# A change to a kernel

A Trainium2 kernel in Tile. Each change is traced through the code before it is run; then its result is given, and at the end why.

## The inputs

From the reference program:

~~~python
kernel_name = 'mk_flamingo_gated_d2_seqx_r4_0fbf85'
~~~

The reference program's inputs, by name, type and shape:

~~~text
x: float32 [4, 512, 256]
ctx_1024: float32 [4, 512, 256]
g_xattn: float32 [2]
g_ffn: float32 [2]
L0_xattn_Wq: float32 [256, 256]
L0_xattn_bq: float32 [256]
L0_xattn_Wk: float32 [256, 256]
L0_xattn_bk: float32 [256]
L0_xattn_Wv: float32 [256, 256]
L0_xattn_bv: float32 [256]
L0_xattn_Wo: float32 [256, 256]
L0_xattn_bo: float32 [256]
L0_ffn_W1: float32 [1024, 256]
L0_ffn_b1: float32 [1024]
L0_ffn_W2: float32 [256, 1024]
L0_ffn_b2: float32 [256]
L1_xattn_Wq: float32 [256, 256]
L1_xattn_Wk: float32 [256, 256]
L1_xattn_Wv: float32 [256, 256]
L1_ffn_W_router: float32 [256, 4]
L1_ffn_W1: float32 [4, 256, 1024]
L1_ffn_b1: float32 [4, 1024]
L1_ffn_Wo: float32 [1024, 256]
L1_ffn_bo: float32 [256]
L1_ffn_ln_gamma: float32 [256]
L1_ffn_ln_beta: float32 [256]
~~~

## The kernel

This version passes the check below. Parts that the changes do not touch are left out, as marked.

~~~python
from contextlib import ExitStack
import numpy as np
import concourse.bass as bass
import concourse.tile as tile
from concourse import mybir
from concourse.bass import ts
# ... lines 7 to 12 stand in the diff
PSUM = bass.MemoryType.PSUM
ET = mybir.EngineType
P = 128
B, S, D = 4, 512, 256
H, DK = 16, 16
NT = S // P
NC = D // P
HG = 4
HP = 32
VW = DK + 1
FF, NF = 1024, 8
# ... lines 24 to 29 stand in the diff
def flamingo_kernel(ctx: ExitStack, tc: tile.TileContext, t: dict, out: bass.AP):
    nc = tc.nc
    ctx.enter_context(
# ... lines 33 to 39 stand in the diff
    def bank_psum(name):
        return ps.tile([P, 512], F32, tag="bank", name=name)
    x = [const.tile([P, NT, D], F32, tag=f"x{b}", name=f"x{b}") for b in range(B)]
    cT = [const.tile([P, NC, S], F32, tag=f"cT{b}", name=f"cT{b}") for b in range(B)]
    def load_batch(b):
        nc.sync.dma_start(out=x[b], in_=t["x"][b].rearrange("(n p) d -> p n d", p=P))
        nc.scalar.dma_start(out=cT[b], in_=t["ctxT"][b].rearrange("(c p) s -> p c s", p=P))
    def load_attn(layer):
        got = []
        for src in ("wq", "wk", "wv"):
            w = const.tile([P, NC, D], F32, tag=f"{src}{layer}", name=f"{src}{layer}")
            nc.sync.dma_start(out=w, in_=t[f"{src}{layer}"].rearrange("(c p) f -> p c f", p=P))
            got.append(w)
        return got
    load_batch(0)
    attn_w = [load_attn(0)]
    qkb = const.tile([P, 2, NC], F32, tag="qkb", name="qkb")
    nc.scalar.dma_start(out=qkb, in_=t["qkb"].rearrange("r p t -> p r t"))
    half = const.tile([P, 2], F32, tag="half", name="half")
    nc.scalar.dma_start(out=half, in_=t["half"])
    ext = const.tile([P, 2, 2, NT], F32, tag="ext", name="ext")
    nc.scalar.dma_start(out=ext, in_=t["ext"])
    rows = const.tile([P, 6, D], F32, tag="rows", name="rows")
    nc.scalar.dma_start(out=rows, in_=t["rows"].partition_broadcast(P))
    bv0, bo0, b20, bo1, gam1, bet1 = (rows[:, i, :] for i in range(6))
    gates = const.tile([P, 4], F32, tag="gates", name="gates")
    nc.scalar.dma_start(out=gates, in_=t["gates"].partition_broadcast(P))
    wo0 = const.tile([P, NC, D], F32, tag="wo0", name="wo0")
    nc.scalar.dma_start(out=wo0, in_=t["wo0"].rearrange("(c p) f -> p c f", p=P))
    b10 = const.tile([P, NF], F32, tag="b10", name="b10")
# ... lines 70 to 96 stand in the diff
    tg = const.tile([P, 4], F32, tag="tg", name="tg")
    nc.scalar.activation(tg, gates, AF.Tanh)
    gx0, gx1, gf0, gf1 = (tg[:, i : i + 1] for i in range(4))
    dec = const.tile([P, P], F32, tag="dec", name="dec")
    nc.gpsimd.iota(
        dec, pattern=[[1, P]], base=0, channel_multiplier=-1, allow_small_or_imprecise_dtypes=True
    )
    nc.scalar.activation(dec, dec, AF.Abs)
    nc.scalar.activation(dec, dec, AF.Exp, scale=-DECAY)
    for row, g in ((bo0, gx0), (b20, gf0), (gam1, gf1), (bet1, gf1)):
        nc.vector.tensor_scalar_mul(row, row, g)
    att = tc.tile_pool(name="att", bufs=2)
    act = att.__enter__()
    kpos = act.tile([P, S], F32, tag="p", name="kpos", bufs=5)
    nc.gpsimd.iota(
        kpos, pattern=[[1, S]], base=0, channel_multiplier=0, allow_small_or_imprecise_dtypes=True
    )
    bqk = const.tile([P, 2, NC, 2], F32, tag="bqk", name="bqk")
    for i in range(2):
        for e in range(2):
            nc.vector.tensor_scalar_mul(bqk[:, i, :, e], qkb[:, i, :], half[:, e : e + 1])
    kext = []
    for tt in range(NC):
        kext.append([])
        for e in range(2):
            kx = act.tile([P, S], F32, tag=f"kx{tt}{e}", name=f"kx{tt}{e}", bufs=1)
            beta = sml.tile([P, NT], F32, tag="beta", name=f"beta{tt}{e}")
            nc.vector.tensor_scalar(beta, ext[:, e, 1, :], bqk[:, 1, tt, e : e + 1], None, ALU.add)
            for kt in range(NT):
                nc.vector.tensor_scalar(
                    kx[:, ts(kt, P)], kpos[:, ts(kt, P)], ext[:, e, 0, kt : kt + 1],
                    beta[:, kt : kt + 1], ALU.mult, ALU.add,
                )
            kext[tt].append(kx)
    kone = const.tile([P, 2], F32, tag="kone", name="kone")
    nc.gpsimd.memset(kone, 1.0)
    nc.vector.tensor_tensor(kone, kone, half, ALU.subtract)
    VC = H * VW + HP - VW
    v_sb = []
    for i in range(2):
        v = act.tile([P, NT, VC + 1], F32, tag=f"v{i}", name=f"v{i}", bufs=1)
        nc.gpsimd.memset(v, 0.0)
        vh = v[:, :, 0 : H * VW].rearrange("p n (h w) -> p n h w", w=VW)
        for n in range(NT):
            nc.gpsimd.memset(vh[:, n, :, DK : DK + 1], 1.0)
        v_sb.append((v, vh))
    tok = sml.tile([P, NT], F32, tag="tokpos", name="tokpos", bufs=1)
    nc.gpsimd.iota(
        tok, pattern=[[-P, NT]], base=0, channel_multiplier=-1, allow_small_or_imprecise_dtypes=True
    )
    m_sb = []
    for layer in range(2):
        m_sb.append([])
        for e in range(2):
            m = act.tile([P, NT, HG, HP], F32, tag=f"m{layer}{e}", name=f"m{layer}{e}", bufs=1)
            nc.gpsimd.memset(m, 0.0)
            if layer == 0:
                for n in range(NT):
                    r = SPARE[e] + 1 + n
                    nc.gpsimd.memset(m[:, n, :, r : r + 1], -1.0)
                    nc.vector.tensor_copy(
                        m[:, n, :, r + NT : r + NT + 1],
                        tok[:, n : n + 1].unsqueeze(1).to_broadcast([P, HG, 1]),
                    )
            m_sb[layer].append(m)
    def quantize(flat, name):
        thr = sml.tile([P, 2], F32, tag="qthr", name=f"qthr_{name}")
        part = sml.tile([P, 1], F32, tag="qpart", name=f"qpart_{name}")
        def total():
            nc.vector.tensor_reduce(part, flat, AX.X, ALU.add, apply_absolute_value=True)
        def limits():
            tot = bank_psum(f"qtot_{name}")
            nc.tensor.matmul(tot[:, 0:1], lhsT=ones, rhs=part, start=True, stop=True)
            mean = sml.tile([P, 1], F32, tag="qmean", name=f"qmean_{name}")
            nc.vector.tensor_scalar(mean, tot[:, 0:1], 1.0 / (D * FF), 1e-5, ALU.mult, ALU.add)
            nc.vector.tensor_scalar(thr[:, 0:1], mean, 0.5, None, ALU.mult)
            nc.vector.tensor_scalar(thr[:, 1:2], mean, -0.5, None, ALU.mult)
# ... lines 174 to 199 stand in the diff
            )
    def transposed(src, dst, c, name):
        pt = bank_psum(f"pt_{name}{c}")
        for n in range(NT):
            nc.tensor.transpose(pt[:, ts(n, P)], src[:, n, ts(c, P)], ident)
        nc.scalar.copy(dst[:, c, :], pt)
    def residual(b, n2, aT, chunks, w, g, name):
        py = []
        def half_of(i):
            def run():
                if i == 0:
                    py.append(bank_psum(f"py_{name}{n2}").rearrange("p (i d) -> p i d", i=2))
                n = 2 * n2 + i
                for c in range(chunks):
                    nc.tensor.matmul(
                        py[0][:, i, :], lhsT=aT[:, c, ts(n, P)], rhs=w[:, c, :],
                        start=(c == 0), stop=(c == chunks - 1),
                    )
                if i == 1:
                    xs = x[b][:, 2 * n2 : 2 * n2 + 2, :]
                    nc.vector.scalar_tensor_tensor(xs, py[0], g, xs, ALU.mult, ALU.add)
            return run
        return [half_of(0), half_of(1)]
    groups = [(layer, b, g // 2, g % 2) for layer in range(2) for b in range(B) for g in range(4)]
    xTs, qs, ks, q2s, pos, os_ = {}, {}, {}, {}, {}, {}
    ps_exp = {}
    def prepare(layer, b):
        nm = f"a{layer}_{b}"
        st = {}
        def norm():
            st["xn"] = act.tile([P, NT, D], F32, tag="xn", name=f"xn_{nm}", bufs=2)
            layernorm(x[b], st["xn"], 1e-5, nm)
        def turn(c):
            def run():
                if c == 0:
                    xTs[layer, b] = act.tile([P, NC, S], F32, tag="xT", name=f"xT_{nm}", bufs=3)
                transposed(st["xn"], xTs[layer, b], c, nm)
            return run
        def values(n2):
            def run():
                wv = attn_w[layer][2]
                vh = v_sb[b % 2][1]
                pv = bank_psum(f"pv{nm}{n2}").rearrange("p (i d) -> p i d", i=2)
                for i in range(2):
                    n = 2 * n2 + i
                    for c in range(NC):
                        nc.tensor.matmul(
                            pv[:, i, :], lhsT=cT[b][:, c, ts(n, P)], rhs=wv[:, c, :],
                            start=(c == 0), stop=(c == NC - 1),
                        )
                for i in range(2):
                    to = vh[:, 2 * n2 + i, :, 0:DK]
                    of = pv[:, i, :].rearrange("p (h d) -> p h d", d=DK)
                    if layer == 0:
                        nc.vector.tensor_tensor(to, of, bv0.rearrange("p (h d) -> p h d", d=DK), ALU.add)
                    else:
                        nc.scalar.activation(to, of, AF.Relu)
            return run
        return [norm, turn(0), turn(1), values(0), values(1)]
    def project(layer, b, tt):
        nm = f"{layer}_{b}{tt}"
        wq, wk, _ = attn_w[layer]
        def product(w, src, name):
            pp = bank_psum(f"{name}{nm}")
            for c in range(NC):
                nc.tensor.matmul(
                    pp, lhsT=w[:, c, ts(tt, P)], rhs=src[:, c, :], start=(c == 0), stop=(c == NC - 1)
                )
            return pp
        def queries():
            pq = product(wq, xTs[layer, b], "pq")
            for e in range(2):
                q = act.tile([P, S], F32, tag="q", name=f"q{nm}{e}", bufs=4)
                if layer == 0:
                    nc.scalar.activation(
                        q, pq, AF.Identity, bias=bqk[:, 0, tt, e : e + 1], scale=half[:, e : e + 1]
# ... lines 276 to 279 left out
        def keys():
            pk = product(wk, cT[b], "pk")
            for e in range(2):
                k = act.tile([P, S], F32, tag="k", name=f"k{nm}{e}", bufs=5)
                if layer == 0:
                    nc.vector.scalar_tensor_tensor(
                        k, pk, half[:, e : e + 1], kext[tt][e], ALU.mult, ALU.add
                    )
                else:
                    nc.scalar.activation(
                        k, pk, AF.Relu, bias=kone[:, e : e + 1], scale=half[:, e : e + 1]
# ... lines 291 to 293 left out
    def score(out_, lhs, rhs, i, n):
        r = slice(i * HP, (i + 1) * HP)
        nc.tensor.matmul(out_, lhsT=lhs[r, ts(n, P)], rhs=rhs[r, :], start=True, stop=True)
    def maxima(v, i):
        g = groups[v // NT]
        n = v % NT
        pm = bank_psum(f"pm{v}{i}")
        score(pm, qs[g], ks[g], i, n)
        m = m_sb[g[0]][g[3]]
        nc.vector.tensor_reduce(m[:, n, i, SPARE[g[3]] : SPARE[g[3]] + 1], pm, AX.X, ALU.max)
    def shift(s):
        g = groups[s]
        m = m_sb[g[0]][g[3]]
        pm = bank_psum(f"pmT{s}")
        for n in range(NT):
            nc.tensor.transpose(pm[:, ts(n, P)], m[:, n].rearrange("p h w -> p (h w)"), ident)
        q2 = act.tile([P, S], F32, tag="q2", name=f"q2_{s}", bufs=2)
        nc.vector.tensor_tensor(q2, qs[g], pm, ALU.subtract)
        q2s[g] = q2
    def weights(u, pair):
        g = groups[u // NT]
        kt = u % NT
        p = act.tile([P, 2, S], F32, tag="p", name=f"p{u}{pair}", bufs=5)
        banks = []
        for i in range(2):
            psc = bank_psum(f"psc{u}{pair}{i}")
# ... lines 320 to 323 left out
        if g[0] == 0:
            d = p[:, :, ts(kt, P)]
            nc.gpsimd.tensor_tensor(d, d, dec.unsqueeze(1).to_broadcast([P, 2, P]), ALU.mult)
        ps_exp[u, pair] = p
    def weighted(u):
        layer, b, tt, e = groups[u // NT]
        kt = u % NT
        if kt == 0:
            pos[u // NT] = pso.tile([P, S], F32, tag="po", name=f"po{u // NT}")
# ... lines 333 to 339 left out
    def finish(s):
        layer, b, tt, e = groups[s]
        st = {}
        def keep():
            st["oT"] = act.tile([P, S], F32, tag="oT", name=f"oT{s}", bufs=2)
            nc.scalar.copy(st["oT"], pos[s])
        def divide():
            pn = bank_psum(f"pn{s}")
            for n in range(NT):
                nc.tensor.transpose(pn[:, ts(n, P)], st["oT"][:, ts(n, P)], ident)
            pn = pn.rearrange("p (n h w) -> p n h w", h=HG, w=HP)
            rec = sml.tile([P, NT, HG], F32, tag="rec", name=f"rec{s}")
            nc.vector.reciprocal(rec, pn[:, :, :, DK])
            if layer == 1:
                nc.vector.tensor_scalar_mul(rec, rec, gx1)
            if (tt, e) == (0, 0):
                os_[layer, b] = act.tile([P, NT, D], F32, tag="o", name=f"o{layer}_{b}", bufs=2)
            ov = os_[layer, b].rearrange("p n (t i e d) -> p n t i e d", t=NC, i=HG, e=2)
            nc.vector.tensor_tensor(
                ov[:, :, tt, :, e, :], pn[:, :, :, 0:DK],
                rec.unsqueeze(3).to_broadcast([P, NT, HG, DK]), ALU.mult,
            )
            if layer == 1 and (tt, e) == (1, 1):
                nc.gpsimd.tensor_tensor(x[b], x[b], os_[layer, b], ALU.add)
        return keep, divide
    def ffn0(b):
        st = {}
        def turn_o(c):
            def run():
                if c == 0:
                    st["oT"] = act.tile([P, NC, S], F32, tag="xT", name=f"oTT{b}", bufs=3)
                    nc.gpsimd.tensor_tensor(
                        x[b], x[b], bo0.unsqueeze(1).to_broadcast([P, NT, D]), ALU.add
                    )
                transposed(os_[0, b], st["oT"], c, f"o{b}")
            return run
        def late(k, n2, *args):
            def run():
                if (args[-1], n2) not in st:
                    st[args[-1], n2] = residual(b, n2, st[args[0]], *args[1:])
                st[args[-1], n2][k]()
            return run
        def norm():
            st["xn"] = act.tile([P, NT, D], F32, tag="xn", name=f"xn_f0_{b}", bufs=2)
            layernorm(x[b], st["xn"], 1e-5, f"f0_{b}")
            nc.gpsimd.tensor_tensor(
                x[b], x[b], b20.unsqueeze(1).to_broadcast([P, NT, D]), ALU.add
            )
        def turn(c):
            def run():
                if c == 0:
                    st["xT"] = act.tile([P, NC, S], F32, tag="xT", name=f"xTf0_{b}", bufs=3)
                transposed(st["xn"], st["xT"], c, f"f0_{b}")
            return run
        def hidden(f):
            def run():
                if f == 0:
                    st["h"] = act.tile([P, NF, S], F32, tag="h", name=f"h{b}", bufs=1)
                ph = bank_psum(f"ph{b}{f}")
                for c in range(NC):
                    nc.tensor.matmul(
                        ph, lhsT=w1q[:, c, ts(f, P)], rhs=st["xT"][:, c, :],
                        start=(c == 0), stop=(c == NC - 1),
                    )
                nc.scalar.activation(st["h"][:, f, :], ph, AF.Relu, bias=b10[:, f : f + 1])
            return run
        nothing = lambda: None
        return [
            turn_o(0), turn_o(1),
            *(late(k, n2, "oT", NC, wo0, gx0, f"wo{b}") for n2 in range(2) for k in range(2)),
            norm, nothing, nothing, nothing,
            turn(0), turn(1),
# ... lines 412 to 417 stand in the diff
        for k, job in enumerate(jobs):
            at = int(2 * (first + (k + 0.5) * (last - first) / len(jobs)))
            places.setdefault((at // 2, at % 2), []).append(job)
    for s in range(len(groups)):
        places.setdefault((NT * s - 1, 0), []).append(lambda s=s: shift(s))
        keep, divide = finish(s)
        places.setdefault((NT * s + NT, 0), []).append(keep)
        places.setdefault((NT * s + NT + 1, 0), []).append(divide)
    for layer in range(2):
        for b in range(B):
            first = 4 * NT * (B * layer + b)
            if first:
                norm, *rest = prepare(layer, b)
                place([norm], first - 15, first - 14)
# ... lines 432 to 441 stand in the diff
        v = u + AHEAD
        for pair in range(2):
            if v < n_units:
                maxima(v, 2 * pair)
                maxima(v, 2 * pair + 1)
            if 0 <= u < n_units:
                weights(u, 1 - pair)
            if pair == 0 and 1 <= u <= n_units:
                weighted(u - 1)
# ... lines 451 to 554 stand in the diff
        o[:, SPARE[e], e, 1, :] = 1.0
        for n in range(NT):
            for kt in range(NT):
                o[:, SPARE[e] + 1 + n, e, 0, kt] = DECAY / SCALE * np.sign(n - kt)
                o[:, SPARE[e] + 1 + NT + n, e, 1, kt] = -DECAY / SCALE * np.sign(n - kt)
    return o.reshape(P, 2, 2, NT)
def _halves():
    o = np.zeros((HG, 2, DK, 2), np.float32)
    for e in range(2):
        o[:, e, :, e] = 1.0
    return o.reshape(P, 2)
def kernel(**inputs):
    import concourse.bacc as _bacc
    from concourse.bass_utils import run_bass_kernel_spmd as _run
    i = {name: np.asarray(v) for name, v in inputs.items()}
    a = {
        "x": i["x"],
        "ctxT": i["ctx_1024"].transpose(0, 2, 1),
        "wq0": i["L0_xattn_Wq"].T,
        "wk0": i["L0_xattn_Wk"].T,
        "wv0": i["L0_xattn_Wv"].T,
        "wo0": i["L0_xattn_Wo"].T,
        "wq1": i["L1_xattn_Wq"].T,
        "wk1": i["L1_xattn_Wk"].T,
        "wv1": i["L1_xattn_Wv"].T,
        "qkb": np.stack(
            [i["L0_xattn_bq"].reshape(NC, P).T, i["L0_xattn_bk"].reshape(NC, P).T]
        ),
        "half": _halves(),
        "ext": _extra_rows(),
        "rows": np.stack(
            [
                i["L0_xattn_bv"], i["L0_xattn_bo"], i["L0_ffn_b2"],
                i["L1_ffn_bo"], i["L1_ffn_ln_gamma"], i["L1_ffn_ln_beta"],
            ]
        ),
        "gates": np.concatenate([i["g_xattn"], i["g_ffn"]]),
        "w10": i["L0_ffn_W1"].T,
# ... lines 593 to 600 stand in the diff
    arrays, aps = {}, {}
    for name, v in a.items():
        arrays[f"in_{name}_dram"] = np.ascontiguousarray(v)
        aps[name] = nc.dram_tensor(f"in_{name}_dram", v.shape, F32, kind="ExternalInput").ap()
    out = nc.dram_tensor("out_dram", (B, S, D), F32, kind="ExternalOutput").ap()
    with tile.TileContext(nc) as tc:
        flamingo_kernel(tc, aps, out)
    r = _run(nc, [arrays], core_ids=[0])
    return r.results[0]["out_dram"]
~~~

## The check

Each version is built for the chip and then run in the instruction-level simulator with its race detector on. The run must end, and the outputs must be finite and agree with the reference within bounds. A version can fail by a data race, a semaphore race, a deadlock, NaN or inf, wrong values, a read of memory that it has not written, or a refusal by the build. The simulator fills memory that was never written with NaN and refuses most reads of bytes that still belong to an earlier tile. Tile gives a tile its slot at its first write; tiles of one tag take their slots in the order in which the code first writes them, while other ready work may be reordered; a deadlock over slots is found when the kernel is built.

## Change 1, to the kernel above

~~~diff
--- before.py
+++ after.py
@@ -7,6 +7,7 @@
 from concourse.masks import make_identity
 from concourse._compat import with_exitstack
 F32 = mybir.dt.float32
+U32 = mybir.dt.uint32
 AF = mybir.ActivationFunctionType
 ALU = mybir.AluOpType
 AX = mybir.AxisListType
@@ -24,6 +25,9 @@
 NE = 4
 SCALE = 1.0 / np.sqrt(DK)
 DECAY = 0.1
+TT = B * NT
+T_FULL = 9
+T_ALL = TT + NE - 1
 AHEAD = 5
 SPARE = (DK, 0)
 @with_exitstack
@@ -33,7 +37,8 @@
         tc.manual_schedule(engines={ET.PE, ET.DVE, ET.Activation, ET.Pool})
     )
     const = ctx.enter_context(tc.tile_pool(name="const", bufs=1))
-    wts = ctx.enter_context(tc.tile_pool(name="wts", bufs=1))
+    wts = ctx.enter_context(tc.tile_pool(name="wts", bufs=3))
+    dram = ctx.enter_context(tc.tile_pool(name="dram", bufs=1, space=bass.MemoryType.DRAM))
     sml = ctx.enter_context(tc.tile_pool(name="sml", bufs=4))
     ps = ctx.enter_context(tc.tile_pool(name="ps", bufs=7, space=PSUM))
     pso = ctx.enter_context(tc.tile_pool(name="pso", bufs=1, space=PSUM))
@@ -70,27 +75,39 @@
     nc.scalar.dma_start(out=b10, in_=t["b10"])
     for b in range(1, B):
         load_batch(b)
-    wff = wts.tile([P, 4 * FF], F32, tag="wff", name="wff")
-    w1q = wff[:, 0 : 2 * FF].rearrange("p (c f) -> p c f", c=NC)
-    w2q = wff[:, 2 * FF : 4 * FF].rearrange("p (c f) -> p c f", c=NF)
+    def weight_place(name):
+        return wts.tile([P, NC * FF + NF], F32, tag="wff", name=name)
+    w1f, w2f = (weight_place(name)[:, 0 : NC * FF] for name in ("w1q", "w2q"))
+    w1q = w1f.rearrange("p (c f) -> p c f", c=NC)
+    w2q = w2f.rearrange("p (c f) -> p c f", c=NF)
     nc.sync.dma_start(out=w1q, in_=t["w10"].rearrange("(c p) f -> p c f", p=P))
     nc.sync.dma_start(out=w2q, in_=t["w20"].rearrange("(c p) f -> p c f", p=P))
     attn_w.append(load_attn(1))
     wr = const.tile([P, NC, NE], F32, tag="wr", name="wr")
     nc.scalar.dma_start(out=wr, in_=t["wr"].rearrange("(c p) e -> p c e", p=P))
-    b1e = const.tile([NE, FF], F32, tag="b1e", name="b1e")
-    nc.scalar.dma_start(out=b1e, in_=t["b1e"])
-    wo1 = const.tile([P, NF, D], F32, tag="wo1", name="wo1")
-    nc.sync.dma_start(out=wo1, in_=t["wo1"].rearrange("(c p) f -> p c f", p=P))
     ident = const.tile([P, P], F32, tag="ident", name="ident")
     make_identity(nc, ident)
     ones = const.tile([P, P], F32, tag="ones", name="ones")
     nc.gpsimd.memset(ones, 1.0)
     power = const.tile([P, NT], F32, tag="power", name="power")
     nc.gpsimd.memset(power, -0.5)
-    pick = const.tile([NE, NE, P], F32, tag="pick", name="pick")
-    for e in range(NE):
-        nc.vector.tensor_copy(pick[:, e, :], ident[:NE, e : e + 1].to_broadcast([NE, P]))
+    before = const.tile([P, P], F32, tag="before", name="before")
+    nc.gpsimd.memset(before, 1.0)
+    nc.gpsimd.affine_select(
+        before, before, pattern=[[1, P]], base=-1, channel_multiplier=-1,
+        compare_op=ALU.is_ge, fill=0.0,
+    )
+    def counting(shape, pattern, base, up, name):
+        c = const.tile([P, *shape], F32, tag=name, name=name)
+        nc.gpsimd.iota(
+            c, pattern=pattern, base=base, channel_multiplier=up,
+            allow_small_or_imprecise_dtypes=True,
+        )
+        return c
+    from_one = counting([P], [[1, P]], 1, 0, "from_one")
+    tiles_of = counting([TT], [[P, TT]], 0, 0, "tiles_of")
+    token = counting([TT], [[P, TT]], 1, 1, "token")
+    part = counting([1], [[0, 1]], 0, 1, "part")
     order = const.tile([P, NT, NE], F32, tag="order", name="order")
     for e in range(NE):
         nc.gpsimd.memset(order[:, :, e : e + 1], float(NE - e))
@@ -174,26 +191,30 @@
         def piece(i):
             def run():
                 w = flat[:, ts(i, 512)]
-                neg = act.tile([P, 512], F32, tag="neg", name=f"neg_{name}{i}", bufs=1)
+                neg = act.tile([P, 512], F32, tag="oT", name=f"neg_{name}{i}", bufs=2)
                 nc.vector.tensor_scalar(neg, w, thr[:, 1:2], None, ALU.is_lt)
                 nc.vector.scalar_tensor_tensor(w, w, thr[:, 0:1], neg, ALU.is_gt, ALU.subtract)
             return run
         return [total, limits, *(piece(i) for i in range(4))]
-    def layernorm(src, dst, eps, name):
-        mv = sml.tile([P, NT, 2], F32, tag="mv", name=f"mv_{name}")
-        for n in range(NT):
+    def moments(src, eps, name):
+        k = src.shape[1]
+        mv = sml.tile([P, NT, 2], F32, tag="mv", name=f"mv_{name}")[:, 0:k, :]
+        for n in range(k):
             st = sml.tile([P, 6], F32, tag="st", name=f"st_{name}{n}")
             nc.vector.bn_stats(st, src[:, n, :])
             nc.vector.bn_aggr(mv[:, n, :], st)
-        var = sml.tile([P, NT], F32, tag="var", name=f"var_{name}")
+        var = sml.tile([P, NT], F32, tag="var", name=f"var_{name}")[:, 0:k]
         nc.gpsimd.tensor_scalar(var, mv[:, :, 1], eps, None, ALU.add)
-        rstd = sml.tile([P, NT], F32, tag="rstd", name=f"rstd_{name}")
-        nc.gpsimd.tensor_tensor(rstd, var, power, ALU.pow)
-        fix = sml.tile([P, NT], F32, tag="fix", name=f"fix_{name}")
+        rstd = sml.tile([P, NT], F32, tag="rstd", name=f"rstd_{name}")[:, 0:k]
+        nc.gpsimd.tensor_tensor(rstd, var, power[:, 0:k], ALU.pow)
+        fix = sml.tile([P, NT], F32, tag="fix", name=f"fix_{name}")[:, 0:k]
         nc.gpsimd.tensor_tensor(fix, rstd, rstd, ALU.mult)
         nc.gpsimd.tensor_tensor(fix, fix, var, ALU.mult)
         nc.gpsimd.tensor_scalar(fix, fix, -0.5, 1.5, ALU.mult, ALU.add)
         nc.gpsimd.tensor_tensor(rstd, rstd, fix, ALU.mult)
+        return mv, rstd
+    def layernorm(src, dst, eps, name):
+        mv, rstd = moments(src, eps, name)
         for n in range(NT):
             nc.gpsimd.tensor_scalar(
                 dst[:, n, :], src[:, n, :], mv[:, n, 0:1], rstd[:, n : n + 1], ALU.subtract, ALU.mult
@@ -412,6 +433,176 @@
             *(hidden(f) for f in range(NF)),
             *(late(k, n2, "h", NF, w2q, gf0, f"f0{b}") for n2 in range(2) for k in range(2)),
         ]
+    rows_d = dram.tile([B * S, 2 * D], F32, tag="rows_d", name="rows_d")
+    onehot = const.tile([P, TT, NE], F32, tag="onehot", name="onehot")
+    rank = const.tile([P, TT, NE], F32, tag="rank", name="rank")
+    count = const.tile([P, TT + 1, NE], F32, tag="count", name="count")
+    nc.gpsimd.memset(count[:, 0, :], 0.0)
+    taken = const.tile([P, NE], F32, tag="taken", name="taken")
+    get = const.tile([P, T_ALL], U32, tag="get", name="get")
+    put = const.tile([P, T_ALL], U32, tag="put", name="put")
+    wrow = const.tile([P, T_ALL], U32, tag="wrow", name="wrow")
+    def route(b):
+        st = {}
+        def norm():
+            st["xn"] = act.tile([P, NT, D], F32, tag="xn", name=f"xn_f1_{b}", bufs=2)
+            layernorm(x[b], st["xn"], 1e-5, f"f1_{b}")
+            nc.gpsimd.tensor_tensor(
+                x[b], x[b], bet1.unsqueeze(1).to_broadcast([P, NT, D]), ALU.add
+            )
+            rd = rows_d[b * S : (b + 1) * S, :].rearrange("(n p) d -> p n d", p=P)
+            nc.sync.dma_start(out=rd[:, :, 0:D], in_=st["xn"])
+            nc.sync.dma_start(out=rd[:, :, D : 2 * D], in_=x[b])
+        def turn(c):
+            def run():
+                if c == 0:
+                    st["xT"] = act.tile([P, NC, S], F32, tag="xT", name=f"xTf1_{b}", bufs=3)
+                transposed(st["xn"], st["xT"], c, f"f1_{b}")
+            return run
+        def logits():
+            plg = bank_psum(f"plg{b}")[:, 0 : NT * NE].rearrange("p (n e) -> p n e", e=NE)
+            for n in range(NT):
+                for c in range(NC):
+                    nc.tensor.matmul(
+                        plg[:, n, :], lhsT=st["xT"][:, c, ts(n, P)], rhs=wr[:, c, :],
+                        start=(c == 0), stop=(c == NC - 1),
+                    )
+            top = sml.tile([P, NT], F32, tag="top", name=f"top{b}")
+            nc.vector.tensor_reduce(top, plg, AX.X, ALU.max)
+            oh = onehot[:, ts(b, NT), :]
+            nc.vector.tensor_tensor(oh, plg, top.unsqueeze(2).to_broadcast([P, NT, NE]), ALU.is_ge)
+            nc.vector.tensor_tensor(oh, oh, order, ALU.mult)
+            nc.vector.tensor_reduce(top, oh, AX.X, ALU.max)
+            nc.vector.tensor_tensor(oh, oh, top.unsqueeze(2).to_broadcast([P, NT, NE]), ALU.is_equal)
+        def ranks():
+            prk = bank_psum(f"prk{b}")[:, 0 : 2 * NT * NE].rearrange(
+                "p (i n e) -> p i n e", i=2, e=NE
+            )
+            oh = onehot[:, ts(b, NT), :]
+            for i, m in enumerate((before, ones)):
+                nc.tensor.matmul(prk[:, i], lhsT=m, rhs=oh, start=True, stop=True)
+            for n in range(NT):
+                k = b * NT + n
+                nc.vector.tensor_tensor(count[:, k + 1, :], count[:, k, :], prk[:, 1, n, :], ALU.add)
+            nc.vector.tensor_tensor(
+                rank[:, ts(b, NT), :], prk[:, 0], count[:, b * NT : (b + 1) * NT, :], ALU.add
+            )
+        return [norm, turn(0), turn(1), logits, ranks]
+    def dispatch(second):
+        tiles = (TT, T_ALL - T_FULL) if second else ((B - 1) * NT, T_FULL)
+        K, T = tiles
+        j0 = T_FULL if second else 0
+        nm = f"d{int(second)}"
+        st = {}
+        def small(shape, tag):
+            return sml.tile([P, *shape], F32, tag=f"d_{tag}", name=f"{tag}_{nm}", bufs=1)
+        def across(v, *shape):
+            return v.to_broadcast([P, *shape])
+        def lists():
+            left = small([NE], "left")
+            if second:
+                nc.vector.tensor_tensor(left, count[:, K, :], taken, ALU.subtract)
+            else:
+                nc.vector.tensor_scalar(left, count[:, K, :], float(1 - P), None, ALU.add)
+            more = small([NE, TT], "more")
+            nc.vector.tensor_tensor(
+                more, across(left.unsqueeze(2), NE, TT), across(tiles_of.unsqueeze(1), NE, TT), ALU.is_gt
+            )
+            n_of = small([NE], "n_of")
+            nc.vector.tensor_reduce(n_of, more, AX.X, ALU.add)
+            ends = small([NE + 1], "ends")
+            nc.vector.memset(ends[:, 0:1], 0.0)
+            nc.vector.tensor_scalar(n_of, n_of, float(P), None, ALU.mult)
+            for e in range(NE):
+                nc.vector.tensor_tensor(
+                    ends[:, e + 1 : e + 2], ends[:, e : e + 1], n_of[:, e : e + 1], ALU.add
+                )
+            if not second:
+                nc.vector.tensor_scalar(ends, ends, float(P * T), None, ALU.min)
+                nc.vector.tensor_tensor(taken, ends[:, 1 : NE + 1], ends[:, 0:NE], ALU.subtract)
+            first = small([NE], "first")
+            if second:
+                nc.vector.tensor_tensor(first, ends[:, 0:NE], taken, ALU.subtract)
+            else:
+                nc.vector.tensor_copy(first, ends[:, 0:NE])
+            at = small([TT, NE], "at")[:, 0:K, :]
+            nc.vector.tensor_tensor(at, rank[:, 0:K, :], across(first.unsqueeze(1), K, NE), ALU.add)
+            ok = small([TT, NE], "ok")[:, 0:K, :]
+            if second:
+                nc.vector.tensor_tensor(
+                    ok, at, across(ends[:, 0:NE].unsqueeze(1), K, NE), ALU.is_ge
+                )
+            else:
+                nc.vector.tensor_tensor(
+                    ok, at, across(ends[:, 1 : NE + 1].unsqueeze(1), K, NE), ALU.is_lt
+                )
+            nc.vector.tensor_tensor(ok, ok, onehot[:, 0:K, :], ALU.mult)
+            nc.vector.scalar_tensor_tensor(at, at, 1.0, ok, ALU.add, ALU.mult)
+            place1 = small([TT], "place1")[:, 0:K]
+            nc.vector.tensor_reduce(place1, at, AX.X, ALU.add)
+            ge = small([TT, T_ALL - T_FULL + 1], "ge")[:, 0:K, 0 : T + 1]
+            nc.vector.tensor_tensor(
+                ge, across(place1.unsqueeze(2), K, T + 1),
+                across(tiles_of[:, 0 : T + 1].unsqueeze(1), K, T + 1), ALU.is_gt,
+            )
+            tid = small([TT, T_ALL - T_FULL], "tid")[:, 0:K, 0:T]
+            nc.vector.tensor_tensor(tid, ge[:, :, 0:T], ge[:, :, 1 : T + 1], ALU.subtract)
+            nc.vector.tensor_tensor(tid, tid, across(token[:, 0:K].unsqueeze(2), K, T), ALU.mult)
+            row1 = small([TT], "row1")[:, 0:K]
+            nc.vector.tensor_reduce(row1, ge[:, :, 1 : T + 1], AX.X, ALU.add)
+            nc.vector.scalar_tensor_tensor(row1, row1, float(-P), place1, ALU.mult, ALU.add)
+            past = small([T_ALL - T_FULL, NE - 1], "past")[:, 0:T, :]
+            nc.vector.tensor_tensor(
+                past, across(tiles_of[:, 0:T].unsqueeze(2), T, NE - 1),
+                across(ends[:, 1:NE].unsqueeze(1), T, NE - 1), ALU.is_ge,
+            )
+            ex = small([T_ALL - T_FULL], "ex")[:, 0:T]
+            nc.vector.tensor_reduce(ex, past, AX.X, ALU.add)
+            nc.vector.tensor_scalar(
+                wrow[:, j0 : j0 + T], ex, float(P), part[:, 0:1], ALU.mult, ALU.add
+            )
+            st.update(tid=tid, row1=row1)
+        def gathered(k0, k1):
+            def run():
+                if k0 == 0:
+                    st["pid"] = bank_psum(f"pid_{nm}")[:, 0:T]
+                for k in range(k0, k1):
+                    sel = act.tile([P, S], F32, tag="oT", name=f"sel_{nm}{k}", bufs=2)[:, 0:P]
+                    nc.vector.tensor_scalar(
+                        sel, from_one, st["row1"][:, k : k + 1], None, ALU.is_equal
+                    )
+                    nc.tensor.matmul(
+                        st["pid"], lhsT=sel, rhs=st["tid"][:, k, :],
+                        start=(k == 0), stop=(k == K - 1),
+                    )
+                if k1 == K:
+                    nc.vector.tensor_scalar(
+                        get[:, j0 : j0 + T], st["pid"], 1.0, -1.0, ALU.max, ALU.add
+                    )
+                    none = small([T_ALL - T_FULL], "none")[:, 0:T]
+                    nc.vector.tensor_scalar(
+                        none, st["pid"], 0.0, float(2 * B * S), ALU.is_equal, ALU.mult
+                    )
+                    nc.vector.scalar_tensor_tensor(
+                        put[:, j0 : j0 + T], st["pid"], -1.0, none, ALU.add, ALU.add
+                    )
+            return run
+        return [lists, *(gathered(k, k + 4) for k in range(0, K, 4))]
+    xg, wg = {}, {}
+    def fetch(j):
+        have = (B if j >= T_FULL else B - 1) * S
+        xg[j] = wts.tile([P, 2 * D], F32, tag="xg", name=f"xg{j}", bufs=4)
+        nc.gpsimd.indirect_dma_start(
+            out=xg[j], out_offset=None, in_=rows_d[0:have, :],
+            in_offset=bass.IndirectOffsetOnAxis(ap=get[:, j : j + 1], axis=0),
+            bounds_check=have - 1, oob_is_err=False,
+        )
+        wg[j] = weight_place(f"wg{j}")
+        nc.gpsimd.indirect_dma_start(
+            out=wg[j], out_offset=None, in_=t["w1e"],
+            in_offset=bass.IndirectOffsetOnAxis(ap=wrow[:, j : j + 1], axis=0),
+            bounds_check=NE * P - 1, oob_is_err=False,
+        )
     n_units = len(groups) * NT
     places: dict[tuple[int, int], list] = {}
     def place(jobs, first, last):
@@ -432,10 +623,16 @@
                 place(rest, first - 12, first - 9)
                 place(project(layer, b, 0), first - 8, first - 6)
             place(project(layer, b, 1), first, first + 2)
-    place(quantize(wff[:, 0 : 2 * FF], "w1"), 4, 10)
-    place(quantize(wff[:, 2 * FF : 4 * FF], "w2"), 10, 16)
+    place(quantize(w1f, "w1"), 4, 10)
+    place(quantize(w2f, "w2"), 10, 16)
     for b, (first, last) in enumerate(((18, 42), (42, 62), (62, 80), (80, 96))):
         place(ffn0(b), first, last)
+    for b in range(B - 1):
+        first = 4 * NT * (B + b + 1) + 2
+        norm, *rest = route(b)
+        place([norm], first, first + 1)
+        place(rest, first + 5, first + 8)
+    place(dispatch(False), n_units - 6, n_units - 2)
     for job in prepare(0, 0) + project(0, 0, 0):
         job()
     for u in range(-AHEAD, n_units + 2):
@@ -451,104 +648,73 @@
             for job in places.pop((u, pair), ()):
                 job()
     assert not places, sorted(places)
+    fetch(0)
+    fetch(1)
     att.__exit__(None, None, None)
     act = ctx.enter_context(tc.tile_pool(name="moe", bufs=2))
-    w1e = act.tile([P, NE, NC, FF], F32, tag="w1e", name="w1e", bufs=1)
-    for e in range(NE):
-        nc.sync.dma_start(out=w1e[:, e], in_=t["w1e"][e].rearrange("(c p) f -> p c f", p=P))
-    def route(b):
-        st = {}
-        def norm():
-            st["xn"] = act.tile([P, NT, D], F32, tag="xn", name=f"xn_f1_{b}")
-            layernorm(x[b], st["xn"], 1e-5, f"f1_{b}")
-            nc.gpsimd.tensor_tensor(
-                x[b], x[b], bet1.unsqueeze(1).to_broadcast([P, NT, D]), ALU.add
-            )
-        def turn(c):
-            def run():
-                if c == 0:
-                    st["xT"] = act.tile([P, NC, S], F32, tag="xT", name=f"xTf1_{b}")
-                transposed(st["xn"], st["xT"], c, f"f1_{b}")
-            return run
-        def logits():
-            plg = bank_psum(f"plg{b}")[:, 0 : NT * NE].rearrange("p (n e) -> p n e", e=NE)
-            for n in range(NT):
+    wo1 = act.tile([P, NF, D], F32, tag="wo1", name="wo1", bufs=1)
+    nc.sync.dma_start(out=wo1, in_=t["wo1"].rearrange("(c p) f -> p c f", p=P))
+    norm3, *rest3 = route(B - 1)
+    norm3()
+    xs, hs = {}, {}
+    def turn_tile(j):
+        pt = bank_psum(f"ptx{j}")[:, 0 : NC * P]
+        for c in range(NC):
+            nc.tensor.transpose(pt[:, ts(c, P)], xg[j][:, ts(c, P)], ident)
+        xs[j] = act.tile([P, NC, P], F32, tag="xs", name=f"xs{j}", bufs=2)
+        nc.vector.tensor_copy(xs[j], pt.rearrange("p (c n) -> p c n", c=NC))
+    def hidden_tile(j):
+        hs[j] = act.tile([P, NF, P], F32, tag="ha", name=f"ha{j}", bufs=2)
+        w = wg[j][:, 0 : NC * FF].rearrange("p (c f) -> p c f", c=NC)
+        for f2 in range(2):
+            ph = bank_psum(f"pg{j}{f2}").rearrange("p (f n) -> p f n", n=P)
+            for f in range(NF // 2):
                 for c in range(NC):
                     nc.tensor.matmul(
-                        plg[:, n, :], lhsT=st["xT"][:, c, ts(n, P)], rhs=wr[:, c, :],
+                        ph[:, f, :], lhsT=w[:, c, ts(f2 * NF // 2 + f, P)], rhs=xs[j][:, c, :],
                         start=(c == 0), stop=(c == NC - 1),
                     )
-            top = sml.tile([P, NT], F32, tag="top", name=f"top{b}")
-            nc.vector.tensor_reduce(top, plg, AX.X, ALU.max)
-            oh = sml.tile([P, NT, NE], F32, tag="oh", name=f"oh{b}")
-            nc.vector.tensor_tensor(oh, plg, top.unsqueeze(2).to_broadcast([P, NT, NE]), ALU.is_ge)
-            nc.vector.tensor_tensor(oh, oh, order, ALU.mult)
-            nc.vector.tensor_reduce(top, oh, AX.X, ALU.max)
-            nc.vector.tensor_tensor(oh, oh, top.unsqueeze(2).to_broadcast([P, NT, NE]), ALU.is_equal)
-            st["oh"] = oh
-        def turn_oh():
-            poh = bank_psum(f"poh{b}")
-            for n in range(NT):
-                nc.tensor.transpose(poh[:NE, ts(n, P)], st["oh"][:, n, :], ident)
-            st["ohT"] = sml.tile([NE, S], F32, tag="ohT", name=f"ohT{b}", bufs=2)
-            nc.scalar.copy(st["ohT"], poh[:NE, :])
-        def masked(e):
-            def run():
-                if e == 0:
-                    st["xm"] = act.tile([P, NE, NC, S], F32, tag="xm", name=f"xm{b}")
-                pe = bank_psum(f"pe{b}{e}")
-                nc.tensor.matmul(pe, lhsT=pick[:, e, :], rhs=st["ohT"], start=True, stop=True)
-                for c in range(NC):
-                    nc.vector.tensor_tensor(st["xm"][:, e, c, :], st["xT"][:, c, :], pe, ALU.mult)
-                if e == 0:
-                    nc.gpsimd.tensor_tensor(
-                        st["xn"], st["xn"], bo1.unsqueeze(1).to_broadcast([P, NT, D]), ALU.add
-                    )
-            return run
-        return st, [norm, turn(0), turn(1), logits, turn_oh, *(masked(e) for e in range(NE))]
-    def experts(b, st, meanwhile):
-        meanwhile = list(meanwhile)
-        def other():
-            if meanwhile:
-                meanwhile.pop(0)()
-        a = act.tile([P, NF, S], F32, tag="a", name=f"a{b}", bufs=1)
-        other()
+            for f in range(NF // 2):
+                fa = f2 * NF // 2 + f
+                nc.scalar.activation(
+                    hs[j][:, fa, :], ph[:, f, :], AF.Gelu,
+                    bias=wg[j][:, NC * FF + fa : NC * FF + fa + 1],
+                )
+    def output_tile(j):
+        y = act.tile([P, D], F32, tag="y", name=f"y{j}", bufs=2)
+        nc.gpsimd.tensor_tensor(y, xg[j][:, 0:D], bo1, ALU.add)
+        py = bank_psum(f"pyf1_{j}")[:, 0:D]
         for f in range(NF):
-            ph = bank_psum(f"pg{b}{f}")
-            for e in range(NE):
-                for c in range(NC):
-                    nc.tensor.matmul(
-                        ph, lhsT=w1e[:, e, c, ts(f, P)], rhs=st["xm"][:, e, c, :],
-                        start=(e == 0 and c == 0), stop=False,
-                    )
-            nc.tensor.matmul(ph, lhsT=b1e[:, ts(f, P)], rhs=st["ohT"], start=False, stop=True)
-            nc.scalar.activation(a[:, f, :], ph, AF.Gelu)
-            other()
-        y = act.tile([P, NT, D], F32, tag="y", name=f"y{b}")
-        for n2 in range(NT // 2):
-            py = bank_psum(f"pyf1_{b}{n2}").rearrange("p (i d) -> p i d", i=2)
-            for i in range(2):
-                n = 2 * n2 + i
-                for f in range(NF):
-                    nc.tensor.matmul(
-                        py[:, i, :], lhsT=a[:, f, ts(n, P)], rhs=wo1[:, f, :],
-                        start=(f == 0), stop=(f == NF - 1),
-                    )
-            sl = slice(2 * n2, 2 * n2 + 2)
-            nc.vector.tensor_tensor(y[:, sl, :], py, st["xn"][:, sl, :], ALU.add)
-            other()
-        layernorm(y, y, 1e-12, f"y{b}")
-        for n in range(NT):
-            nc.vector.tensor_tensor(y[:, n, :], y[:, n, :], gam1, ALU.mult)
-            nc.vector.tensor_tensor(y[:, n, :], y[:, n, :], x[b][:, n, :], ALU.add)
-            nc.sync.dma_start(out=out[b, ts(n, P), :], in_=y[:, n, :])
-    st, jobs = route(0)
-    for job in jobs:
-        job()
-    for b in range(B):
-        following = route(b + 1) if b + 1 < B else (None, [])
-        experts(b, st, following[1])
-        st = following[0]
+            nc.tensor.matmul(
+                py, lhsT=hs[j][:, f, :], rhs=wo1[:, f, :], start=(f == 0), stop=(f == NF - 1)
+            )
+        nc.vector.tensor_tensor(y, y, py, ALU.add)
+        mv, rstd = moments(y.unsqueeze(1), 1e-12, f"y{j}")
+        nc.vector.tensor_scalar(y, y, mv[:, 0, 0:1], rstd[:, 0:1], ALU.subtract, ALU.mult)
+        nc.vector.tensor_tensor(y, y, gam1, ALU.mult)
+        nc.vector.tensor_tensor(y, y, xg[j][:, D : 2 * D], ALU.add)
+        nc.gpsimd.indirect_dma_start(
+            out=out.rearrange("b s d -> (b s) d"),
+            out_offset=bass.IndirectOffsetOnAxis(ap=put[:, j : j + 1], axis=0),
+            in_=y, in_offset=None, bounds_check=B * S - 1, oob_is_err=False,
+        )
+    later = [*rest3, *dispatch(True)]
+    turn_tile(0)
+    for j in range(T_ALL + 1):
+        if j + 2 < T_ALL:
+            if j + 2 == T_FULL:
+                while later:
+                    later.pop(0)()
+            fetch(j + 2)
+        if j + 1 < T_ALL:
+            turn_tile(j + 1)
+        if j < T_ALL:
+            hidden_tile(j)
+        if j > 0:
+            output_tile(j - 1)
+        for _ in range(2):
+            if later and j > 0:
+                later.pop(0)()
 def _extra_rows():
     o = np.zeros((HG, HP, 2, 2, NT), np.float32)
     for e in range(2):
@@ -593,8 +759,13 @@
         "b10": i["L0_ffn_b1"].reshape(NF, P).T,
         "w20": i["L0_ffn_W2"].T,
         "wr": i["L1_ffn_W_router"],
-        "w1e": i["L1_ffn_W1"],
-        "b1e": i["L1_ffn_b1"],
+        "w1e": np.concatenate(
+            [
+                i["L1_ffn_W1"].reshape(NE, NC, P, FF).transpose(0, 2, 1, 3).reshape(NE * P, NC * FF),
+                i["L1_ffn_b1"].reshape(NE, NF, P).transpose(0, 2, 1).reshape(NE * P, NF),
+            ],
+            axis=1,
+        ),
         "wo1": i["L1_ffn_Wo"],
     }
     nc = _bacc.Bacc("TRN2", target_bir_lowering=False, num_devices=1)
~~~

### Trace

1. Hunks, in order.
- Constants: U32, TT=16, T_FULL=9, T_ALL=19.
- Pools: `wts` goes to 3 buffers and a DRAM pool is added.
- `wff` becomes tiles of 2056 floats (8224 B); `b1e`, `wo1` and `pick` leave `const`; `before`, `from_one`, `tiles_of`, `token` and `part` enter.
- `neg` moves to tag `oT`; `moments` is split out of `layernorm`.
- New: `dispatch`, `fetch`, `rows_d`, `onehot`, `rank`, `count`, `taken`, `get`, `put`, `wrow`; `route` is moved here and rewritten.
- Placement of `route(0..2)` and `dispatch(False)`; the tail is rewritten per 128-token tile with indirect DMAs.
- Host: `w1e` is packed with its bias.

2. Does SBUF still hold it? Bytes per partition, rounded up to 32.
- `const`: x 16384, cT 16384, six attention weights 12288, rows 6144, wo0 2048, five 512 B squares 2560, small tiles about 1696. Sum 57504.
- `wts`: 3×8224 + 4×2048 = 32864.
- `att`: p 20480, kx 8192, v 9216, m 8192, oT 4096, xn 8192, xT 12288, q 8192, k 10240, q2 4096, o 8192, h 16384. Sum 117760.
- `sml`: old and shared tags 1568, `d_` tags 2624 (`ge` 704, `tid` 640, three of 256, the rest small).

Total 212320. The Trainium skill's SBUF page gives about 208 KiB usable. It fits by about 500 bytes, provided the unprinted lines allocate nothing else. The `moe` phase is much smaller than `att`.

3. Slots of `wff`. w1q and w2q take two, wg0 the third. wg1 needs w1q's slot; its last reader is `hidden` in ffn0(3), before unit 96, and `fetch(1)` follows the loop. At j=1 `fetch(3)` needs wg0, whose last reader `hidden_tile(0)` was written in trip 0. In general wg(j+2) needs `hidden_tile(j-1)`. xg has 4: `fetch(4)` at j=2 needs xg0, last read by `output_tile(0)` in trip 1. At j=16, `fetch(18)` needs wg15, read in trip 15. xs, ha and y have two each, and their old readers are written earlier. No cycle.

4. Does `pid`, open over several jobs, starve the bank tag? dispatch(False) has four jobs, at units 122.5, 123.5, 124.5 and 125.5. One bank stays open from the second to the fourth while many bank tiles pass. If slots rotated strictly this would deadlock. The existing `residual` py already spans a unit: four maxima plus four psc tiles, eight in seven slots. Slots therefore come from a free pool, and six remain. `pid` is alone in its bank, so its start flag at k=0 clears no other group.

5. Tag `oT`, two slots. Keep for s=30 runs at (124,0) and divide at (125,0); `gathered` at (124,1) writes four sel tiles between them. One slot is held; each sel is read at once by its own matmul, written before the next sel, so the other slot is reused. This is ordered on DVE and PE without a loop.

6. Tag `xn`, two slots. prepare(1,2) writes at (81,1), route(0) at (82,1), ffn0(3) norm at (84,0): 80+6.5·16/24=84.33. Both slots are then held, so Pool waits for prepare's turn(1) at (85,0). Does PE need Pool in between? Units 84 and 85 are layer 1, so the `dec` product on Pool is skipped (`if g[0] == 0`). divide of s=20 needs an `o` slot, freed by the x[0] addition at unit 81, earlier on Pool. PE gets to turn(1), so Pool resumes: a stall only.

7. Tag `xT`, three slots, at unit 87: xTs[1,2] (to about 98), ffn0(3)'s xT (to 93), route(0)'s xT. xTs[1,1] ended near 82 and the oTT tile near 84. Exactly three.

8. Is x[b] final when routed? route(0) starts at unit 82; divide for s=19 with its x addition is at 81. For b=2, divide is at 113 and route at 114. ranks(2) lands at 121.6, before dispatch at 122.5. For b=3, divide runs at 129, inside `range(-AHEAD, n_units + 2)`, before `norm3()`.

9. Ranks. `before[p,i]` keeps 1 where i-p-1≥0, so the matmul counts earlier tokens of the tile. `ones` gives tile totals, summed in `count`, whose entry 0 is memset. Each tensor_tensor has one PSUM input. The values are small integers in fp32.

10. First dispatch, K=12, T=9. `left`=count-127; left>128i counts full tiles. 1536 tokens over four experts leave remainders summing to 0, 128, 256 or 384, so at least 9 full tiles exist; `ALU.min` caps at 1152. place1 runs 1..1152; tid marks its tile; row1 is 1..128, or 0 when the token is not taken, and `from_one` never equals 0. `pid` = token+1. All nine tiles are full.

11. Second dispatch, K=16, T=10. Tokens with rank≥taken remain: 896, at most 7+3=10 tiles. `tiles_of[:, 0:11]` lies within 16. Empty rows: get=0, a valid row; put=-1+4096=4095>2047, skipped by bounds_check. ex≤3, so wrow≤511. Each token is written exactly once.

12. Is rows_d written before the gathers? j<9 reads rows 0:1536, written by route 0..2; j≥9 reads all 2048 after norm3 in the code. The skill's DMA page says two DMAs on one engine are not ordered without the semaphore. rows_d is a pool tile, so its write-to-read dependency is tracked. The nine `later` jobs drain two per trip from j=1 and end at j=5, before `fetch(9)` at j=7.

13. Output scatters to `out` touch distinct tokens, so they cannot overlap in bytes. wff columns 2048..2055 of w1f and w2f are unwritten but never read; wg fills all 2056. The bias slice NC*FF+fa matches the host's transposed [expert, p, f] packing, and the weights match [expert, p, c, f].

14. Arithmetic of the output: y = xn + bo1 + product, normalised, times gam1, plus x + bet1 from columns D:2D. This equals the removed path: bet1 was added to x before the store.

15. Forecast: no fault found, and a pass is expected. The riskiest new access is the gather from `rows_d`, closed by its being a tracked DRAM tile. SBUF is tight, with about 500 bytes left. Remaining doubt lies in builder rules for the indirect DMAs.

Verdict before the run: it passes the check (chance of passing: 76 in 100).

### Result

The version passed the check. It also gave the right result on a Trainium2 chip.

## Why change 1 passed

A near version deadlocked:

~~~text
DeadlockException: Deadlock detected!
Tile xg3_6433 (needed by I-6436, InstDMACopy from kernel.py::595) is waiting for a slot of tag 'xg' of pool 'wts' (bufs=3); all of that tag's slots are held by xg0_6336, xg1_6344, xg2_6393.
If the tiles on a line above must be live at the same time, raise bufs= for their tag or give some of them another tag.
  line 777, in kernel: with tile.TileContext(nc) as tc:
~~~

From that version to this one:

~~~diff
--- before.py
+++ after.py
@@ -568,5 +568,5 @@
                     st["pid"] = bank_psum(f"pid_{nm}")[:, 0:T]
                 for k in range(k0, k1):
-                    sel = sml.tile([P, P], F32, tag="sel", name=f"sel_{nm}{k}", bufs=2)
+                    sel = act.tile([P, S], F32, tag="oT", name=f"sel_{nm}{k}", bufs=2)[:, 0:P]
                     nc.vector.tensor_scalar(
                         sel, from_one, st["row1"][:, k : k + 1], None, ALU.is_equal
@@ -592,5 +592,5 @@
     def fetch(j):
         have = (B if j >= T_FULL else B - 1) * S
-        xg[j] = wts.tile([P, 2 * D], F32, tag="xg", name=f"xg{j}", bufs=3)
+        xg[j] = wts.tile([P, 2 * D], F32, tag="xg", name=f"xg{j}", bufs=4)
         nc.gpsimd.indirect_dma_start(
             out=xg[j], out_offset=None, in_=rows_d[0:have, :],
~~~

The tightest place is the prefetch ring of `xg`. Trip j writes `fetch(j + 2)` before `output_tile(j - 1)`. At j=1, `fetch(3)` is written while `xg0` still awaits `nc.gpsimd.tensor_tensor(y, xg[j][:, 0:D], bo1, ALU.add)` and the later addition of `xg[j][:, D : 2 * D]`, both in `output_tile(0)`. So `xg0` to `xg3` are live together. `bufs=4` gives `xg3` the fourth slot; `fetch(4)` at j=2 takes the slot that `output_tile(0)` released in trip 1.

With `bufs=3`, the message shows `xg3_6433` waiting while `xg0_6336`, `xg1_6344` and `xg2_6393` hold every slot. `turn_tile(0)` has already read `xg0`, but its two remaining readers, in `output_tile(0)`, come after the waiting DMA, and the first of them is on the same Pool queue, which `manual_schedule` covers, so the release can never come. The deciding rule, tiles live together need that many slots, comes from the message and the code's order.

The other hunk likely pays for the slot. By the printed shapes this version needs 212320 bytes a partition. Keeping `sel` in `sml` would add 1024, giving 213344, above the skill's roughly 212992. That combination was not run.

The trace in hindsight. Step 3 decided it: it placed `fetch(4)` at j=2 after `output_tile(0)` in trip 1, which is exactly the release that three slots lack at `fetch(3)`. It did not spell out that fewer slots would block. Step 2's sum recounts to 212320 bytes, about 500 below about 212,800. It rests on the unprinted lines allocating nothing, as it says, and the pass settles that the build found room. Step 12 relies on Tile tracking the DRAM tile; the correct runs on simulator and chip agree with it. The doubt in step 15 about builder rules for the indirect DMAs is also settled.

To carry over. When a change adds a prefetched tile, count its live copies at the point where the fetch is written, including those whose last reader comes later in the same trip, and compare with `bufs`. If a slot is added near the SBUF limit, re-add the bytes.
